# A change to a kernel

A Trainium2 kernel in Tile for eight cores. Each change is traced through the code before it is run; then its result is given, and at the end why.

## The reference

~~~python
import numpy as np
import jax
import jax.numpy as jnp
def _softmax(x, axis=-1):
    return jax.nn.softmax(x, axis=axis)
def _gelu(x):
    return jax.nn.gelu(x, approximate=True)
def _silu(x):
    return jax.nn.silu(x)
def _sigmoid(x):
    return jax.nn.sigmoid(x)
def _layernorm(x, axis=-1, eps=1e-05):
    m = jnp.mean(x, axis=axis, keepdims=True)
    v = jnp.var(x, axis=axis, keepdims=True)
    return (x - m) / jnp.sqrt(v + eps)
def _scatter_add(tgt, idx, src, axis=0):
    return tgt.at[idx].add(src)
def _segment_sum(src, seg, n):
    return jax.ops.segment_sum(src, seg, n)
kernel_name = 'mk_seq_preln_d1_jaxref_r8_38cda3'
def setup_float32(seed: int=0):
    np.random.seed(seed)
    _w = jnp.asarray
    def _L0_attn_setup():
        import jax, jax.numpy as jnp
        import numpy as np
        HEADS, D_MODEL, D_V = (16, 128, 64)
        D_K = D_MODEL // HEADS
        key = jax.random.key(0)
        k1, k2, k3, k4, k5 = jax.random.split(key, 5)
        B, T = (2, 256)
        s = 1.0 / np.sqrt(D_MODEL)
        return {'x': jax.random.normal(k1, (B, T, D_MODEL), dtype=jnp.float32), 'Wq': jax.random.normal(k2, (D_MODEL, HEADS * D_K), dtype=jnp.float32) * s, 'Wk': jax.random.normal(k3, (D_MODEL, HEADS * D_K), dtype=jnp.float32) * s, 'Wv': jax.random.normal(k4, (D_MODEL, HEADS * D_V), dtype=jnp.float32) * s, 'Wo': jax.random.normal(k5, (HEADS * D_V, D_MODEL), dtype=jnp.float32) * (1.0 / np.sqrt(HEADS * D_V))}
    _L0_attn_in = _L0_attn_setup()
    def _L0_ffn_setup():
        import jax, jax.numpy as jnp
        import numpy as np
        NUM_EXPERTS = 8
        EXPERT_CAPACITY = 2.0
        key = jax.random.key(0)
        k1, k2, k3, k4 = jax.random.split(key, 4)
        B, T, C, H, E = (4, 512, 128, 512, NUM_EXPERTS)
        x = jax.random.normal(k1, (B, T, C), jnp.float32)
        gate_w = jax.random.normal(k2, (C, E), jnp.float32) * 0.02
        w1 = jax.random.normal(k3, (E, C, H), jnp.float32) * 0.02
        w2 = jax.random.normal(k4, (E, H, C), jnp.float32) * 0.02
        return {'x': x, 'gate_w': gate_w, 'w1': w1, 'w2': w2}
    _L0_ffn_in = _L0_ffn_setup()
    _d = {'L0_attn_x': _L0_attn_in['x'], 'L0_attn_Wq': _L0_attn_in['Wq'], 'L0_attn_Wk': _L0_attn_in['Wk'], 'L0_attn_Wv': _L0_attn_in['Wv'], 'L0_attn_Wo': _L0_attn_in['Wo'], 'L0_ffn_gate_w': _L0_ffn_in['gate_w'], 'L0_ffn_w1': _L0_ffn_in['w1'], 'L0_ffn_w2': _L0_ffn_in['w2']}
    _x0 = _d['L0_attn_x']
    _d['L0_attn_x'] = jax.random.normal(jax.random.fold_in(jax.random.key(0), 1), (16, 256, 128), dtype=_x0.dtype)
    del _x0
    return _d
def reference_float32(L0_attn_x, L0_attn_Wq, L0_attn_Wk, L0_attn_Wv, L0_attn_Wo, L0_ffn_gate_w, L0_ffn_w1, L0_ffn_w2):
    def _L0_attn_ref(x, Wq, Wk, Wv, Wo):
        import jax, jax.numpy as jnp
        import numpy as np
        HEADS, D_MODEL, D_V = (16, 128, 64)
        D_K = D_MODEL // HEADS
        B, T, _ = x.shape
        scale = jnp.asarray(np.sqrt(D_K), x.dtype)
        q = (x @ Wq).reshape(B, T, HEADS, D_K).transpose(0, 2, 1, 3)
        k = (x @ Wk).reshape(B, T, HEADS, D_K).transpose(0, 2, 1, 3)
        v = (x @ Wv).reshape(B, T, HEADS, D_V).transpose(0, 2, 1, 3)
        scores = jnp.einsum('bhqd,bhkd->bhqk', q, k) / scale
        causal = jnp.triu(jnp.ones((T, T), dtype=bool), k=1)
        scores = jnp.where(causal, jnp.asarray(-jnp.inf, scores.dtype), scores)
        attn = jax.nn.softmax(scores, axis=-1)
        ctx = jnp.einsum('bhqk,bhkd->bhqd', attn, v)
        out = ctx.transpose(0, 2, 1, 3).reshape(B, T, HEADS * D_V)
        return out @ Wo
    def _L0_ffn_ref(x, gate_w, w1, w2):
        import jax, jax.numpy as jnp
        import numpy as np
        NUM_EXPERTS = 8
        EXPERT_CAPACITY = 2.0
        B, T, C = x.shape
        E = gate_w.shape[1]
        cap = int(EXPERT_CAPACITY * T / E)
        scores = jnp.einsum('BTC,CE->BTE', x, gate_w)
        probs = jax.nn.softmax(scores, axis=-1)
        probs_et = jnp.transpose(probs, (0, 2, 1))
        top_p, top_idx = jax.lax.top_k(probs_et, cap)
        xin = jnp.take_along_axis(x[:, None, :, :], top_idx[..., None], axis=2)
        h = jax.nn.gelu(jnp.einsum('BElC,ECH->BElH', xin, w1), approximate=False)
        y = jnp.einsum('BElH,EHC->BElC', h, w2)
        y = y * top_p[..., None]
        b_idx = jnp.arange(B)[:, None, None]
        out = jnp.zeros((B, T, C), x.dtype).at[b_idx, top_idx].add(y)
        return out
    x = L0_attn_x
    x = x + _L0_attn_ref(_layernorm(x, axis=-1), L0_attn_Wq, L0_attn_Wk, L0_attn_Wv, L0_attn_Wo)
    x = x + _L0_ffn_ref(_layernorm(x, axis=-1), L0_ffn_gate_w, L0_ffn_w1, L0_ffn_w2)
    return x
_drawn_inputs = setup_float32
def setup_float32(seed=0):
    import zlib
    import numpy as np
    out = dict(_drawn_inputs(seed))
    spreads = {}
    factors = {'L0_ffn_gate_w': 5.358, 'L0_ffn_w1': 4.79, 'L0_ffn_w2': 4.711}
    for name, (base, spread) in spreads.items():
        noise = np.random.default_rng([zlib.crc32(name.encode()), seed]).standard_normal(out[name].shape)
        drawn = base * np.exp(spread * noise) if base else spread * noise
        out[name] = jnp.asarray(drawn.astype(out[name].dtype))
    for name, factor in factors.items():
        out[name] = (out[name] * factor).astype(out[name].dtype)
    return out
def setup_inputs():
    return {k: jnp.asarray(v).astype(jnp.bfloat16) for k, v in setup_float32(0).items()}
def reference(**inputs):
    out = reference_float32(**{k: v.astype(jnp.float32) for k, v in inputs.items()})
    return jax.tree.map(lambda v: v.astype(jnp.bfloat16), out)
~~~

## The kernel

This version passes the check below.

~~~python
import numpy as np
import ml_dtypes
import concourse.bass as bass
from concourse import mybir
F32 = mybir.dt.float32
BF = mybir.dt.bfloat16
I32 = mybir.dt.int32
ALU = mybir.AluOpType
ACT = mybir.ActivationFunctionType
AX = mybir.AxisListType
PSUM = bass.MemoryType.PSUM
D = 128
H = 16
DV = 64
E = 8
HID = 512
CAP = 64
ACT_E = (2, 3, 6, 7)
def input_shard_spec():
    return {"L0_attn_x": (("core_a", "core_b", "hbm"), None, None)}
def _consts(nc):
    i = np.arange(128)
    ident = np.eye(128, dtype=np.float32)
    slot = np.arange(CAP)
    iota = np.concatenate([slot, 2 * slot - 255])
    iota = np.broadcast_to(iota, (128, 2 * CAP)).astype(np.float32)
    mean = np.full((128, 128), 1.0 / 128, np.float32)
    sel = np.zeros((128, E, 128), np.float32)
    for r in range(24):
        sel[r, r % 8, :] = 1.0
    cb = np.concatenate([ident, mean, iota, sel.reshape(128, -1)], axis=1).astype(ml_dtypes.bfloat16)
    qm = np.stack([((i // 8) % 4 == j) for j in range(4)], axis=1).astype(np.float32)
    eps = np.full((128, 1), 1e-5, np.float32)
    tie = np.stack([255 - i, 127 - i], axis=1).astype(np.int32)
    tie = np.repeat(tie[:, :, None], E, axis=2).reshape(128, 16).view(np.float32)
    cf = np.concatenate([qm, eps, tie, ident], axis=1).astype(np.float32)
    return nc.inline_tensor(np.ascontiguousarray(cb), name="cb"), nc.inline_tensor(np.ascontiguousarray(cf), name="cf")
def kernel(tc, ins, outs):
    nc = tc.nc
    x = ins["L0_attn_x"]
    out = outs[0]
    cb_d, cf_d = _consts(nc)
    V, A, G, T, S_ = nc.vector, nc.scalar, nc.gpsimd, nc.tensor, nc.sync
    with (
        tc.tile_pool(name="w", bufs=1) as wp,
        tc.tile_pool(name="pt", bufs=6) as ptp,
        tc.tile_pool(name="s", bufs=2) as sp,
        tc.tile_pool(name="ct", bufs=5) as ctp,
        tc.tile_pool(name="htp", bufs=5) as htp,
        tc.tile_pool(name="cx", bufs=2, space=PSUM) as pcx,
        tc.tile_pool(name="yy", bufs=1, space=PSUM) as py,
        tc.tile_pool(name="ms", bufs=1, space=PSUM) as pms,
    ):
        sc_cm = tc.tile_pool(name="sc", bufs=2, space=PSUM, reuse_waits="tile")
        psc = sc_cm.__enter__()
        def bank(pool, shape, dt, name):
            t = pool.tile([128, 2048 // (2 if dt == BF else 4)], dt, name=name)
            n = int(np.prod(shape[1:]))
            v = t[0 : shape[0], 0:n]
            if len(shape) == 3:
                v = v.rearrange("p (a b) -> p a b", b=shape[2])
            elif len(shape) == 4:
                v = v.rearrange("p (a b c) -> p a b c", b=shape[2], c=shape[3])
            return v
        A.preload_act_table_set("natural_log_exp_and_others")
        x_sb = wp.tile([128, 4, D], BF, name="x_sb")
        cb = wp.tile([128, 384 + E * 128], BF, name="cb")
        cf = wp.tile([128, 149], F32, name="cf")
        wq = wp.tile([128, 128], BF, name="wq")
        wk = wp.tile([128, 128], BF, name="wk")
        wv = wp.tile([128, H * DV], BF, name="wv")
        wo = wp.tile([128, 4, 2, D], BF, name="wo")
        gw = wp.tile([128, E], BF, name="gw")
        w1 = wp.tile([128, E, HID], BF, name="w1")
        w2 = wp.tile([128, E, 4, D], BF, name="w2")
        xr = x.rearrange("b (k p) c -> p (b k) c", p=128)
        S_.dma_start(out=x_sb[:, 0:2, :], in_=xr[:, 0:2, :])
        A.dma_start(out=cf[:, 0:21], in_=cf_d[:, 0:21])
        G.dma_start(out=cb[:, 0:128], in_=cb_d[:, 0:128])
        S_.dma_start(out=wq[:], in_=ins["L0_attn_Wq"][:, :])
        S_.dma_start(out=wk[:], in_=ins["L0_attn_Wk"][:, :])
        S_.dma_start(out=x_sb[:, 2:4, :], in_=xr[:, 2:4, :])
        S_.dma_start(out=wv[:], in_=ins["L0_attn_Wv"][:, :])
        wod = ins["L0_attn_Wo"].rearrange("(pr f j d) c -> f d j pr c", pr=2, f=2, j=4, d=64)
        for f in range(2):
            for pr in range(2):
                S_.dma_start(out=wo[64 * f : 64 * f + 64, :, pr, :], in_=wod[f, :, :, pr, :])
        S_.dma_start(out=gw[:], in_=ins["L0_ffn_gate_w"][:, :])
        S_.dma_start(out=cf[:, 21:149], in_=cf_d[:, 21:149])
        S_.dma_start(out=cb[:, 128:], in_=cb_d[:, 128:])
        S_.dma_start(out=w1[:], in_=ins["L0_ffn_w1"].rearrange("e c h -> c e h"))
        S_.dma_start(out=w2[:], in_=ins["L0_ffn_w2"].rearrange("e (k p) c -> p e k c", p=128))
        ident = cb[:, 0:128]
        mean = cb[:, 128:256]
        iota = cb[:, 256:384].rearrange("p (u s) -> p u s", u=2)
        sel = cb[0:24, 384:].rearrange("p (e m) -> p e m", m=128)
        qmask = cf[:, 0:4]
        eps = cf[:, 4:5]
        tie = cf[:, 5:21].rearrange("p (a e) -> p a e", e=E)
        identf = cf[:, 21:149]
        def stats(src, tag):
            st = sp.tile([128, 2, 6], F32, name="st" + tag)
            mv = sp.tile([128, 2, 2], F32, name="mv" + tag)
            lv = sp.tile([128, 2], F32, name="lv" + tag)
            rs = sp.tile([128, 2], F32, name="rs" + tag)
            for i in range(2):
                V.bn_stats(out=st[:, i, :], in_=src(i))
            for i in range(2):
                V.bn_aggr(out=mv[:, i, :], in_=st[:, i, :])
            A.activation(lv[:], mv[:, :, 1], ACT.Ln, bias=eps)
            A.activation(rs[:], lv[:], ACT.Exp, scale=-0.5)
            return mv, rs
        def apply(dst, src, mv, rs):
            for i in range(2):
                V.tensor_scalar(
                    out=dst[:, i, :], in0=src(i), scalar1=mv[:, i, 0:1], scalar2=rs[:, i : i + 1],
                    op0=ALU.subtract, op1=ALU.mult,
                )
        zz = wp.tile([128, 512], BF, name="zz")
        V.memset(zz[:], 0.0)
        dum = wp.tile([128, 1], F32, name="dum")
        kq = wp.tile([128, 2, 2, 256], BF, name="kq")
        qm = wp.tile([128, 4, 512], BF, name="qm")
        v = wp.tile([128, 4, H, DV + 1], BF, name="v")
        x2 = wp.tile([128, 4, D], F32, name="x2")
        G.memset(v[:, :, :, DV : DV + 1], 1.0)
        xnT = [None, None]
        def warm(n):
            dm = psc.tile([128, 2, 512], F32, name="sc")[:, 0, :]
            for _ in range(n):
                T.matmul(dm, lhsT=zz[:, 0:128], rhs=zz[:], start=True, stop=True)
        xnb = [None, None]
        lnst = [None, None]
        def ln_stats(b):
            lnst[b] = stats(lambda i: x_sb[:, 2 * b + i, :], "1")
        def ln_apply(b):
            xnb[b] = sp.tile([128, 2, D], BF, name="xn")
            apply(xnb[b], lambda i: x_sb[:, 2 * b + i, :], *lnst[b])
        def ln_transpose(b, pool, name):
            tp = bank(pool, [128, 2, 128], BF, name)
            for i in range(2):
                T.transpose(tp[:, i, :], xnb[b][:, i, :], ident)
            xnT[b] = sp.tile([128, 2, 128], BF, name="xt")
            V.tensor_copy(xnT[b][:], tp)
        def qk_mm(b, which, pool, name):
            p = bank(pool, [128, 256], F32, name)
            T.matmul(p, lhsT=(wq if which == "q" else wk)[:], rhs=xnT[b][:].rearrange("p a b -> p (a b)"), start=True, stop=True)
            return p
        def q_mask(b, j, src):
            ts = slice(256 * b, 256 * b + 256)
            V.tensor_scalar(out=qm[:, j, ts], in0=src, scalar1=qmask[:, j : j + 1], scalar2=None, op0=ALU.mult)
        def v_mm(i, hh, pool, name):
            vps = bank(pool, [128, 8, 64], F32, name)
            T.matmul(vps.rearrange("p h d -> p (h d)"), lhsT=xnT[i // 2][:, i % 2, :], rhs=wv[:, hh * 512 : (hh + 1) * 512], start=True, stop=True)
            return vps
        def v_ev(i, hh, vps, eng):
            dst = v[:, i, 8 * hh : 8 * hh + 8, 0:DV]
            if eng is A:
                A.copy(dst, vps)
            else:
                V.tensor_copy(dst, vps)
        def scores(b, j, half):
            sc = psc.tile([128, 2, 512], F32, name="sc")
            t0 = b * 256
            for u in range(2):
                g = half * 2 + u
                rows = slice(32 * g, 32 * g + 32)
                T.matmul(sc[:, u, 128:384], lhsT=kq[rows, b, 0, 0:128], rhs=qm[rows, j, t0 : t0 + 256], start=True, stop=True)
                T.matmul(sc[:, u, 0:128], lhsT=kq[rows, b, 0, 128:256], rhs=qm[rows, j, t0 + 128 : t0 + 256], start=True, stop=True)
            return sc
        def probs(sc):
            pt = ptp.tile([128, 2, 384], BF, name="pt")
            A.activation(pt[:], sc[:, :, 0:384], ACT.Exp, scale=8.0 ** -0.5)
            dg = pt[:, :, 0:256].rearrange("p a (k q) -> p a k q", q=128)
            G.affine_select(
                out=dg, in_=dg, pattern=[[0, 2], [0, 2], [1, 128]], compare_op=ALU.is_ge, fill=0.0, base=0, channel_multiplier=-1,
            )
            return pt
        def ctx_mm(b, j, pts, pool=None, nm="cx"):
            cxs = []
            for q in range(2):
                cx = bank(pool or pcx, [128, 4, DV + 1], F32, nm)
                for g in range(4):
                    h = 4 * g + j
                    pt, u = pts[g // 2], g % 2
                    if q == 0:
                        T.matmul(cx[:, g, :], lhsT=pt[:, u, 128:256], rhs=v[:, 2 * b, h, :], start=True, stop=True)
                    else:
                        T.matmul(cx[:, g, :], lhsT=pt[:, u, 256:384], rhs=v[:, 2 * b, h, :], start=True, stop=False)
                        T.matmul(cx[:, g, :], lhsT=pt[:, u, 0:128], rhs=v[:, 2 * b + 1, h, :], start=False, stop=True)
                cxs.append(cx)
            return cxs
        def norm(cxs):
            cn = sp.tile([128, 2, 4, DV], BF, name="cn")
            rd = sp.tile([128, 2, 4], F32, name="rd")
            for q in range(2):
                V.reciprocal(rd[:, q], cxs[q][:, :, DV])
            for q in range(2):
                V.tensor_tensor(out=cn[:, q], in0=cxs[q][:, :, 0:DV], in1=rd[:, q].unsqueeze(2).to_broadcast([128, 4, DV]), op=ALU.mult)
            return cn
        def ctx_tr(cn):
            tp = bank(pms, [128, 2, 2, 128], BF, "ms")
            for q in range(2):
                for pr in range(2):
                    T.transpose(tp[:, q, pr, :], cn[:, q, 2 * pr : 2 * pr + 2, :].rearrange("p a d -> p (a d)"), ident)
            return tp
        def ct_ev(tp):
            ct = ctp.tile([128, 2, 2, 128], BF, name="ct")
            V.tensor_copy(ct[:], tp)
            return ct
        def wo_mm(y, j, ct):
            for q in range(2):
                for pr in range(2):
                    T.matmul(
                        y[:, q, :], lhsT=ct[:, q, pr, :], rhs=wo[:, j, pr, :],
                        start=(j == 0 and pr == 0 and q == 0), stop=(j == 3 and pr == 1), skip_group_check=True,
                    )
        def chain(b, st, pool, pname):
            x2b = lambda i: x2[:, 2 * b + i, :]
            sb = lambda shape, dt, name: sp.tile(shape, dt, name=name)
            xn2 = sb([128, 2, D], BF, "xn2")
            bst, mv, lv, rs = sb([128, 2, 6], F32, "st2"), sb([128, 2, 2], F32, "mv2"), sb([128, 2], F32, "lv2"), sb([128, 2], F32, "rs2")
            tp = bank(pool, [128, 2, 128], F32, pname)
            for i in range(2):
                T.transpose(tp[:, i, :], x2b(i), identf)
            x2T = sb([128, 2, 128], F32, "x2T")
            yield
            for i in range(2):
                V.bn_stats(out=bst[:, i, :], in_=x2b(i))
            A.copy(x2T[:], tp)
            yield
            for i in range(2):
                V.bn_aggr(out=mv[:, i, :], in_=bst[:, i, :])
            gp = bank(pool, [128, 2, E], F32, pname)
            for i in range(2):
                T.matmul(gp[:, i, :], lhsT=x2T[:, i, :], rhs=gwc[:], start=True, stop=True)
            A.activation(lv[:], mv[:, :, 1], ACT.Ln, bias=eps)
            A.activation(rs[:], lv[:], ACT.Exp, scale=-0.5)
            yield
            mx = sb([128, 2], F32, "mx")
            V.tensor_reduce(out=mx[:], in_=gp, axis=AX.X, op=ALU.max)
            yield
            ex = sb([128, 2, E], F32, "ex")
            V.tensor_tensor(out=ex[:], in0=gp, in1=mx[:].unsqueeze(2).to_broadcast([128, 2, E]), op=ALU.subtract)
            sm = sb([128, 2], F32, "sm")
            for i in range(2):
                A.activation(ex[:, i, :], ex[:, i, :], ACT.Exp, scale=rs[:, i : i + 1], accum_out=sm[:, i : i + 1])
            st["last"] = sm
            yield
            rsm = sb([128, 2], F32, "rsm")
            V.reciprocal(rsm[:], sm[:])
            yield
            p = sb([128, 2, E], F32, "p")
            V.scalar_tensor_tensor(
                out=p[:], in0=ex[:], scalar=1e-30, in1=rsm[:].unsqueeze(2).to_broadcast([128, 2, E]), op0=ALU.max, op1=ALU.mult
            )
            yield
            key = sb([128, 2, E], F32, "key")
            V.scalar_tensor_tensor(
                out=key[:].bitcast(I32), in0=p[:].bitcast(I32), scalar=-256, in1=tie.bitcast(I32), op0=ALU.bitwise_and, op1=ALU.bitwise_or
            )
            yield
            k3 = sb([128, 2, 3, E], BF, "k3")
            r1 = sb([128, 2, E], F32, "r1")
            V.tensor_copy(k3[:, :, 0, :], key[:])
            yield
            V.tensor_tensor(out=r1[:], in0=key[:], in1=k3[:, :, 0, :], op=ALU.subtract)
            V.tensor_tensor(out=k3[:, :, 1, :], in0=key[:], in1=k3[:, :, 0, :], op=ALU.subtract)
            yield
            V.tensor_tensor(out=k3[:, :, 2, :], in0=r1[:], in1=k3[:, :, 1, :], op=ALU.subtract)
            nkey = sb([128, 2, E], F32, "nkey")
            V.tensor_scalar(out=nkey[:], in0=key[:], scalar1=-1.0, scalar2=None, op0=ALU.mult)
            yield
            kp = bank(pms, [24, 2, 128], BF, "ms")
            for i in range(2):
                T.transpose(kp[:, i, :], k3[:, i].rearrange("p a e -> p (a e)"), ident)
            pb = sb([128, 2, E], BF, "pb")
            V.tensor_copy(pb[:], p[:])
            yield
            kt = sb([24, 256], BF, "kt")
            A.copy(kt[:], kp.rearrange("p a b -> p (a b)"))
            st.update(key=key, nkey=nkey, xn2=xn2, pb=pb, kt=kt)
            apply(xn2, x2b, mv, rs)
            yield
        o_sb = wp.tile([128, 4, D], BF, name="o_sb")
        def kb_mm(st, qd):
            for u in range(2):
                kb = bank(pk, [128, 2, 256], F32, "pk")
                for w in range(2):
                    T.matmul(kb[:, w, :], lhsT=sel[:, 4 * qd + 2 * u + w, :], rhs=st["kt"][:], start=True, stop=True)
                st["kb", qd, u] = kb
            st["vV", qd] = sp.tile([128, 2, 2], F32, name="vV")
            st["vA", qd] = sp.tile([128, 2, 2], F32, name="vA")
            if "S" not in st:
                st["S"] = sp.tile([128, 2, E, CAP], BF, name="S")
                st["xin"] = sp.tile([128, E, CAP], BF, name="xin")
                st["spt"] = sp.tile([128, 4, 256], BF, name="spt")
                st["ys"] = sp.tile([128, 4, D], BF, name="ys")
                st["ps"] = sp.tile([128, 4], F32, name="ps")
        def countV(st, qd):
            for i in range(2):
                for w in range(2):
                    e = 4 * qd + w
                    jk = sp.tile([128, 256], BF, name="jkv")
                    V.tensor_scalar(out=jk[:], in0=st["kb", qd, 0][:, w, :], scalar1=st["key"][:, i, e : e + 1], scalar2=0.0, op0=ALU.is_gt, op1=ALU.add, accum_out=st["vV", qd][:, i, w : w + 1])
                    yield
        def countA(st, qd):
            for i in range(2):
                for w in range(2):
                    e = 4 * qd + 2 + w
                    jk = sp.tile([128, 256], BF, name="jka")
                    A.activation(jk[:], st["kb", qd, 1][:, w, :], ACT.Sign, bias=st["nkey"][:, i, e : e + 1], accum_out=st["vA", qd][:, i, w : w + 1])
        def onehot(st, qd):
            for u, n in ((0, "vV"), (1, "vA")):
                V.tensor_tensor(
                    out=st["S"][:, :, 4 * qd + 2 * u : 4 * qd + 2 * u + 2, :],
                    in0=iota[:, u, :].unsqueeze(1).unsqueeze(1).to_broadcast([128, 2, 2, CAP]),
                    in1=st[n, qd][:].unsqueeze(3).to_broadcast([128, 2, 2, CAP]), op=ALU.is_equal,
                )
                yield
        def gather(st, qd, pool, nm):
            xb = pool.tile([128, 512], F32, name=nm)
            S = st["S"]
            for i in range(2):
                T.matmul(xb[:, 0:256], lhsT=st["xn2"][:, i, :], rhs=S[:, i, 4 * qd : 4 * qd + 4, :].rearrange("p e s -> p (e s)"), start=(i == 0), stop=(i == 1))
            for w in range(4):
                e, u = 4 * qd + w, w % 2
                for i in range(2):
                    T.matmul(xb[64 * u : 64 * u + 64, 256 + w // 2 : 257 + w // 2], lhsT=S[:, i, e, :], rhs=st["pb"][:, i, e : e + 1], start=(i == 0), stop=(i == 1))
            st["xb", qd] = xb
        def xin_ev(st, qd, eng):
            xb = st["xb", qd]
            dst = st["xin"][:, 4 * qd : 4 * qd + 4, :].rearrange("p e s -> p (e s)")
            f = A.copy if eng is A else V.tensor_copy
            f(dst, xb[:, 0:256])
            f(st["ps"][:, 2 * qd : 2 * qd + 2], xb[:, 256:258])
        def s_tr(st, qd, pool, nm):
            tp = bank(pool, [128, 2, 256], BF, nm)
            for c in range(2):
                for i in range(2):
                    T.transpose(tp[:, c, 128 * i : 128 * i + 128], st["S"][:, i, 4 * qd + 2 * c : 4 * qd + 2 * c + 2, :].rearrange("p e s -> p (e s)"), ident)
            st["tp", qd] = tp
        def s_ev(st, qd, eng):
            (A.copy if eng is A else V.tensor_copy)(st["spt"][:, 2 * qd : 2 * qd + 2, :], st["tp", qd])
        def h_mm(st, qd, half, dst):
            for w in range(2):
                e = 4 * qd + 2 * half + w
                for hc in range(4):
                    T.matmul(dst[:, w, hc, :], lhsT=w1[:, e, hc * 128 : (hc + 1) * 128], rhs=st["xin"][:, e, :], start=True, stop=True)
        def y_mm(st, qd, half, ht, yp):
            for k in range(4):
                for u in range(2):
                    e = 4 * qd + 2 * half + u
                    T.matmul(yp[64 * u : 64 * u + 64, half, :], lhsT=ht[:, u, k, :], rhs=w2[:, e, k, :], start=(k == 0), stop=(k == 3))
        def y_ev(st, qd, yp):
            V.tensor_tensor(out=st["ys"][:, 2 * qd : 2 * qd + 2, :], in0=yp, in1=st["ps"][:, 2 * qd : 2 * qd + 2].unsqueeze(2).to_broadcast([128, 2, D]), op=ALU.mult)
        def combine(st, qd, op):
            for c in (2 * qd, 2 * qd + 1):
                for q in range(2):
                    T.matmul(op[:, q, :], lhsT=st["spt"][:, c, 128 * q : 128 * q + 128], rhs=st["ys"][:, c, :], start=(c == 0 and q == 0), stop=(c == 3), skip_group_check=True)
        def o_add(b, op):
            V.tensor_tensor(out=o_sb[:, 2 * b : 2 * b + 2, :], in0=op, in1=x2[:, 2 * b : 2 * b + 2, :], op=ALU.add)
        def run(g, n=99):
            for _ in range(n):
                if next(g, 1) == 1:
                    return
        ALLE = {mybir.EngineType.PE, mybir.EngineType.Activation, mybir.EngineType.DVE, mybir.EngineType.Pool}
        states = [{}, {}]
        gwc = wp.tile([128, E], F32, name="gwc")
        with tc.manual_schedule(engines=ALLE):
            warm(10)
            ln_stats(0)
            ln_apply(0)
            ln_stats(1)
            ln_transpose(0, pms, "ms")
            ln_apply(1)
            warm(1)
            kp = qk_mm(0, "k", pcx, "cx")
            qp = qk_mm(0, "q", pcx, "cx")
            v00 = v_mm(0, 0, py, "yy")
            v01 = v_mm(0, 1, pms, "ms")
            A.copy(kq[:, 0, 0, :], kp)
            q_mask(0, 0, qp)
            V.tensor_copy(kq[:, 0, 1, :], qp)
            v_ev(0, 0, v00, A)
            q_mask(0, 1, kq[:, 0, 1, :])
            seq = [(b, j, h) for b in range(2) for j in range(4) for h in range(2)]
            sc = [scores(*seq[0]), scores(*seq[1])]
            v11 = v_mm(1, 1, pcx, "cx")
            v10 = v_mm(1, 0, py, "yy")
            pt = {}
            pt[0] = probs(sc.pop(0))
            v_ev(0, 1, v01, V)
            xnT[1] = sp.tile([128, 2, 128], BF, name="xt")
            v_ev(1, 1, v11, V)
            q_mask(0, 2, kq[:, 0, 1, :])
            v_ev(1, 0, v10, V)
            sc.append(scores(*seq[2]))
            pt[1] = probs(sc.pop(0))
            tp1 = bank(pms, [128, 2, 128], BF, "ms")
            for i in range(2):
                T.transpose(tp1[:, i, :], xnb[1][:, i, :], ident)
            q_mask(0, 3, kq[:, 0, 1, :])
            V.tensor_copy(xnT[1][:], tp1)
            sc.append(scores(*seq[3]))
            pt[2] = probs(sc.pop(0))
            cts = {}
            x2v = lambda b: x2[:, 2 * b : 2 * b + 2, :]
            ch = [None, None]
            def step(n=1):
                for _ in range(n):
                    next(ch[0])
            def more(k):
                if k < 16:
                    sc.append(scores(*seq[k]))
            dm = bank(pcx, [128, 512], F32, "cx")
            for _ in range(1):
                T.matmul(dm, lhsT=zz[:, 0:128], rhs=zz[:], start=True, stop=True)
            cn = None
            XV = {0: (2, 0), 1: (2, 1), 2: (3, 0), 3: (3, 1)}
            for J in range(7):
                b, j = J // 4, J % 4
                more(2 * J + 4)
                tp = ctx_tr(cn) if J else None
                cxs = ctx_mm(b, j, [pt[2 * J], pt[2 * J + 1]])
                if J:
                    cts[J - 1] = ct_ev(tp)
                pt[2 * J + 3] = probs(sc.pop(0))
                if J == 0:
                    kqp = bank(py, [128, 2, 256], F32, "yy")
                    for i, w in enumerate((wk, wq)):
                        T.matmul(kqp[:, i, :], lhsT=w[:], rhs=xnT[1][:].rearrange("p a b -> p (a b)"), start=True, stop=True)
                if J in XV:
                    vps = v_mm(*XV[J], pms, "ms")
                if J == 1:
                    y = bank(py, [128, 2, D], F32, "yy")
                if 1 <= J <= 4:
                    wo_mm(y, J - 1, cts[J - 1])
                if J == 4:
                    mp = bank(pms, [128, E], F32, "ms")
                    T.matmul(mp, lhsT=mean, rhs=gw[:], start=True, stop=True)
                more(2 * J + 5)
                if 2 * J + 4 < 16:
                    pt[2 * J + 4] = probs(sc.pop(0))
                if J == 0:
                    A.copy(kq[:, 1], kqp)
                if J in XV:
                    v_ev(*XV[J], vps, A)
                if J == 5:
                    ch[0] = chain(0, states[0], py, "yy")
                    step(1)
                cn = norm(cxs)
                if J == 1:
                    for jj in range(4):
                        q_mask(1, jj, kq[:, 1, 1, :])
                if J == 4:
                    V.tensor_tensor(out=gwc[:], in0=gw[:], in1=mp, op=ALU.subtract)
                    V.tensor_tensor(out=x2v(0), in0=y, in1=x_sb[:, 0:2, :], op=ALU.add)
            sc_cm.__exit__(None, None, None)
            pk_cm = tc.tile_pool(name="pk", bufs=4, space=PSUM, reuse_waits="tile")
            pk = pk_cm.__enter__()
            s0, s1 = states
            c0 = ch[0]
            run(c0, 1)
            cx7 = ctx_mm(1, 3, [pt[14], pt[15]], pk, "pk")
            tp = ctx_tr(cn)
            run(c0, 1)
            cts[6] = ct_ev(tp)
            run(c0, 1)
            cn = norm(cx7)
            run(c0, 1)
            y = bank(py, [128, 2, D], F32, "yy")
            for jj in range(3):
                wo_mm(y, jj, cts[4 + jj])
            tp = ctx_tr(cn)
            run(c0, 2)
            cts[7] = ct_ev(tp)
            run(c0, 1)
            wo_mm(y, 3, cts[7])
            run(c0, 1)
            V.tensor_tensor(out=x2v(1), in0=y, in1=x_sb[:, 2:4, :], op=ALU.add)
            c1 = chain(1, s1, py, "yy")
            run(c0, 1)
            run(c1, 1)
            run(c0, 1)
            run(c1, 1)
            run(c0)
            kb_mm(s0, 0)
            run(c1, 1)
            a0, a1 = countV(s0, 0), countV(s0, 1)
            run(a0, 1)
            run(c1, 2)
            countA(s0, 0)
            kb_mm(s0, 1)
            run(a0)
            run(c1, 1)
            oh0, oh1 = onehot(s0, 0), onehot(s0, 1)
            run(a1, 1)
            run(c1, 1)
            run(a1, 1)
            run(c1, 1)
            run(a1, 1)
            run(c1, 1)
            run(a1, 1)
            run(c1, 1)
            run(oh0, 1)
            run(c1, 1)
            run(oh0)
            run(c1, 1)
            run(c1)
            countA(s0, 1)
            A.activation(dum[:], s1["last"][:, 0:1], ACT.Gelu)
            kb_mm(s1, 0)
            gather(s0, 0, pcx, "cx")
            b0, b1 = countV(s1, 0), countV(s1, 1)
            run(b0, 2)
            countA(s1, 0)
            run(oh1)
            gather(s0, 1, pcx, "cx")
            kb_mm(s1, 1)
            run(b0)
            xin_ev(s0, 0, V)
            run(b1, 2)
            xin_ev(s0, 1, V)
            run(onehot(s1, 0))
            countA(s1, 1)
            gather(s1, 0, pcx, "cx")
            run(b1)
            hts = {}
            def h_half(st, b, qd, hf):
                hp = bank(pk, [128, 2, 4, CAP], F32, "pk")
                h_mm(st, qd, hf, hp)
                ht = htp.tile([128, 2, 4, CAP], BF, name="ht")
                A.activation(ht[:], hp, ACT.Gelu)
                hts[b, qd, hf] = ht
            h_half(s0, 0, 0, 0)
            h_half(s0, 0, 0, 1)
            run(onehot(s1, 1))
            xin_ev(s1, 0, V)
            gather(s1, 1, pcx, "cx")
            s_tr(s0, 0, pms, "ms")
            h_half(s0, 0, 1, 0)
            h_half(s0, 0, 1, 1)
            xin_ev(s1, 1, V)
            s_ev(s0, 0, V)
            yp = bank(py, [128, 2, D], F32, "yy")
            y_mm(s0, 0, 0, hts[0, 0, 0], yp)
            y_mm(s0, 0, 1, hts[0, 0, 1], yp)
            h_half(s1, 1, 0, 0)
            s_tr(s0, 1, pms, "ms")
            s_ev(s0, 1, V)
            y_ev(s0, 0, yp)
            yp = bank(pcx, [128, 2, D], F32, "cx")
            y_mm(s0, 1, 0, hts[0, 1, 0], yp)
            y_mm(s0, 1, 1, hts[0, 1, 1], yp)
            h_half(s1, 1, 0, 1)
            y_ev(s0, 1, yp)
            op0 = bank(pms, [128, 2, D], F32, "ms")
            combine(s0, 0, op0)
            h_half(s1, 1, 1, 0)
            combine(s0, 1, op0)
            h_half(s1, 1, 1, 1)
            o_add(0, op0)
            yp1 = bank(py, [128, 2, D], F32, "yy")
            y_mm(s1, 0, 0, hts[1, 0, 0], yp1)
            s_tr(s1, 0, pms, "ms")
            s_ev(s1, 0, V)
            y_mm(s1, 0, 1, hts[1, 0, 1], yp1)
            y_ev(s1, 0, yp1)
            s_tr(s1, 1, pms, "ms")
            s_ev(s1, 1, V)
            yp2 = bank(pcx, [128, 2, D], F32, "cx")
            y_mm(s1, 1, 0, hts[1, 1, 0], yp2)
            op1 = bank(pcx, [128, 2, D], F32, "cx")
            combine(s1, 0, op1)
            y_mm(s1, 1, 1, hts[1, 1, 1], yp2)
            y_ev(s1, 1, yp2)
            combine(s1, 1, op1)
            o_add(1, op1)
        pk_cm.__exit__(None, None, None)
        every = wp.tile([128, 8, 4 * D], BF, name="every")
        with tc.collective(replica_groups=[list(range(8))], shared_outs=[every[:]], sems=1) as cc:
            (recv,) = cc.sems
            cc.remote_dma_broadcast_einops(every[:], o_sb[:].rearrange("p a c -> p (a c)"), remote_sem=recv, repeat="R p f -> S p R f")
            cc.wait_inc(recv, 16, acquire=[every[:]])
        nc.sync.dma_start(
            out=out.rearrange("(r b) (k p) c -> p (r b k) c", r=8, p=128),
            in_=every[:].rearrange("p r (a c) -> p (r a) c", c=D),
        )
~~~

## The check

Each version is built for the chip and then run in the instruction-level simulator with its race detector on. The run must end, and the outputs must be finite and agree with the reference within bounds. A version can fail by a data race, a semaphore race, a deadlock, NaN or inf, wrong values, a read of memory that it has not written, or a refusal by the build. The simulator fills memory that was never written with NaN and refuses most reads of bytes that still belong to an earlier tile. Tile gives a tile its slot at its first write; tiles of one tag take their slots in the order in which the code first writes them, while other ready work may be reordered; a deadlock over slots is found when the kernel is built. The race detector takes semaphore waits and drains, with what follows from them, as order. Queue order serves between TensorE's matmuls and transposes, except in the row-tile case below; on another engine it does not order a compute instruction's write after an earlier compute instruction's read, whatever the distance. It also counts as data races, when nothing orders them, two engines on one PSUM bank and 32-partition quadrant, reads included; two matmuls from different row tiles of one tiling mode into one bank and quadrant; and two Pool instructions in which different Q7 cores both read or both write the same 16 partitions, the cores being counted from each operand's start partition. A wait on an engine's compute instruction covers its earlier compute instructions. Most reads of SBUF or PSUM bytes last written under another tensor's name are refused, padding included.

## Change 1, to the kernel above

~~~diff
--- before.py
+++ after.py
@@ -584,6 +584,6 @@
             cc.remote_dma_broadcast_einops(every[:], o_sb[:].rearrange("p a c -> p (a c)"), remote_sem=recv, repeat="R p f -> S p R f")
             cc.wait_inc(recv, 16, acquire=[every[:]])
         nc.sync.dma_start(
-            out=out.rearrange("(r b) (k p) c -> p (r b k) c", r=8, p=128),
-            in_=every[:].rearrange("p r (a c) -> p (r a) c", c=D),
+            out=out.rearrange("rb (p k) c -> p rb (k c)", p=128),
+            in_=every[:].rearrange("p r (a c) -> p (r a) c", c=2*D),
         )
~~~

### Trace

1. The diff has one hunk, in the final `nc.sync.dma_start`. The `out=` view changes from `"(r b) (k p) c -> p (r b k) c"` with r=8, p=128 to `"rb (p k) c -> p rb (k c)"` with p=128. The `in_=` view of `every` changes its inner split from c=D (128) to c=2*D (256). Touched: the DRAM output and the read view of SBUF tile `every`, [128, 8, 512] BF. No pool tag, PSUM bank or semaphore is altered.

2. Shapes. `out` has the shape of x over all cores: 16 batches, 256 tokens, 128 channels. Old output view: p=128, (r b k) = 8·2·2 = 32, c=128. Old input view: `every` is [128, 8, 512]; a = 512/128 = 4, so [128, 32, 128]. These match. New output view: rb=16, 256 = p·k with p=128 gives k=2, so [128, 16, (2·128)=256]. New input view: a = 512/256 = 2, so [128, 16, 256]. These match too, so no shape refusal follows.

3. Is the grouping `(k c)` expressible as one stride? In `out`, element (rb, t, c) lies at rb·32768 + t·128 + c. With t = p·2 + k, the strides are p: 256, k: 128, c: 1. k's step 128 equals c's count 128, so (k c) merges to step 1, count 256. The view is legal: [[256,128],[32768,16],[1,256]]. On the SBUF side the partition is dim 0, (r a) merges because r's step 512 equals 2·256, and the inner run is 256 contiguous elements. Nothing runs past the row: 16·256 = 4096 = 8·512. The DMA is bf16 to bf16 on the SP queue, with no cast.

4. Which token does partition p of `every` hold? Trace back to the load: `xr = x.rearrange("b (k p) c -> p (b k) c", p=128)`. There t = k·128 + p, and slot b·2+k of `x_sb` on partition p holds token k·128+p of batch b. The load hunks are unchanged.

5. Does any step between load and store permute tokens into t = 2p + k? `x2v(0)` adds `y` to `x_sb[:, 0:2, :]`, slot by slot. `scores` uses key chunk `kq[rows, b, 0, 0:128]` against `qm[rows, j, t0 : t0 + 256]`, with the causal mask on diagonal blocks by `affine_select`; that is block order k·128+p. `o_add` writes `o_sb[:, 2 * b : 2 * b + 2, :]` from `op` plus `x2` at the same slots. So `o_sb[p, 2b+k, c]` is token k·128+p of local batch b. No permutation occurs.

6. The broadcast: `o_sb[:].rearrange("p a c -> p (a c)")` is [128, 512], and lands as `every[p, r, 512]` with rank r. Inner index a·128+c, a = 2b+k. So `every[p, r, (2b+k)·128 + c]` holds batch 2r+b, token k·128+p.

7. New store by hand. First trip, p=0, rb=0: inner 0..127 is `every[0,0,0:128]`, token 0, stored to t = 0: correct. Inner 128..255 is token 128 (k=1, p=0), stored to t = 2·0+1 = 1: wrong. Middle, p=64, k=0: holds token 64, stored to t=128. Last, p=127: k=0 holds token 127, stored to t=254; k=1 holds token 255, stored to t=255: correct. Only (p=0,k=0) and (p=127,k=1) agree; 254 of 256 tokens per batch are misplaced.

8. Could the batch index hide anything? rb = 2r+b on both sides, so the batch is right and only tokens within it are permuted. Rows for different tokens carry independently drawn x through the residual sum, so misplaced rows differ at order one, far beyond a bf16-scale tolerance. The exact bound is not printed, yet no useful bound admits that.

9. Is the order still held? The DMA still reads `every` after `cc.wait_inc(recv, 16, acquire=[every[:]])`, and the same bytes are read in total. Every output element is named once: p·256 + inner covers 0..32767 per rb. No race, unwritten output or overlap arises. The descriptors become 512 B runs, 128·16 of them over 16 engines, 128 each, well below 65,535.

10. Weighing: the build has legal, matching views; synchronisation is as before; values are finite. The certain fault is the token permutation on store, met on every schedule at the output comparison. The forecast is wrong values.

Verdict before the run: it gives wrong values (chance of passing: 2 in 100).

### Result

The version gave wrong values.

~~~text
AssertionError: relative error 1.392521e+00 > 2e-2
assert 1.3925207263817054 < 0.02
~~~

## Trying a fix

Step 7 found this fault: the relative error 1.392521e+00 against 2e-2 is its token permutation. The store line set it off. A repair must make `x2` and `o_sb` hold token 2p+k, with attention still in natural order; `tie` follows the token numbering.

~~~diff
--- before.py
+++ after.py
@@ -32,5 +32,5 @@
     qm = np.stack([((i // 8) % 4 == j) for j in range(4)], axis=1).astype(np.float32)
     eps = np.full((128, 1), 1e-5, np.float32)
-    tie = np.stack([255 - i, 127 - i], axis=1).astype(np.int32)
+    tie = np.stack([255 - 2 * i, 254 - 2 * i], axis=1).astype(np.int32)
     tie = np.repeat(tie[:, :, None], E, axis=2).reshape(128, 16).view(np.float32)
     cf = np.concatenate([qm, eps, tie, ident], axis=1).astype(np.float32)
@@ -74,11 +74,11 @@
         w1 = wp.tile([128, E, HID], BF, name="w1")
         w2 = wp.tile([128, E, 4, D], BF, name="w2")
-        xr = x.rearrange("b (k p) c -> p (b k) c", p=128)
-        S_.dma_start(out=x_sb[:, 0:2, :], in_=xr[:, 0:2, :])
+        xr = x.rearrange("b (p k) c -> p b (k c)", p=128)
+        S_.dma_start(out=x_sb[:, 0:2, :].rearrange("p a c -> p (a c)"), in_=xr[:, 0, :])
         A.dma_start(out=cf[:, 0:21], in_=cf_d[:, 0:21])
         G.dma_start(out=cb[:, 0:128], in_=cb_d[:, 0:128])
         S_.dma_start(out=wq[:], in_=ins["L0_attn_Wq"][:, :])
         S_.dma_start(out=wk[:], in_=ins["L0_attn_Wk"][:, :])
-        S_.dma_start(out=x_sb[:, 2:4, :], in_=xr[:, 2:4, :])
+        S_.dma_start(out=x_sb[:, 2:4, :].rearrange("p a c -> p (a c)"), in_=xr[:, 1, :])
         S_.dma_start(out=wv[:], in_=ins["L0_attn_Wv"][:, :])
         wod = ins["L0_attn_Wo"].rearrange("(pr f j d) c -> f d j pr c", pr=2, f=2, j=4, d=64)
@@ -142,5 +142,5 @@
                 T.transpose(tp[:, i, :], xnb[b][:, i, :], ident)
             xnT[b] = sp.tile([128, 2, 128], BF, name="xt")
-            V.tensor_copy(xnT[b][:], tp)
+            V.tensor_copy(xnT[b][:].rearrange("p a (m i) -> p i (a m)", i=2), tp)
         def qk_mm(b, which, pool, name):
             p = bank(pool, [128, 256], F32, name)
@@ -203,9 +203,9 @@
             for q in range(2):
                 for pr in range(2):
-                    T.transpose(tp[:, q, pr, :], cn[:, q, 2 * pr : 2 * pr + 2, :].rearrange("p a d -> p (a d)"), ident)
+                    T.transpose(tp[:, pr, q, :], cn[:, q, 2 * pr : 2 * pr + 2, :].rearrange("p a d -> p (a d)"), ident)
             return tp
         def ct_ev(tp):
             ct = ctp.tile([128, 2, 2, 128], BF, name="ct")
-            V.tensor_copy(ct[:], tp)
+            V.tensor_copy(ct[:], tp.rearrange("p r q (m k) -> p k r (q m)", k=2))
             return ct
         def wo_mm(y, j, ct):
@@ -402,5 +402,5 @@
                 T.transpose(tp1[:, i, :], xnb[1][:, i, :], ident)
             q_mask(0, 3, kq[:, 0, 1, :])
-            V.tensor_copy(xnT[1][:], tp1)
+            V.tensor_copy(xnT[1][:].rearrange("p a (m i) -> p i (a m)", i=2), tp1)
             sc.append(scores(*seq[3]))
             pt[2] = probs(sc.pop(0))
~~~

The load places token 2p+k in slot k. The copies into `xnT` restore natural order for the causal blocks, and `ct_ev` regroups the context, so `y`, `x_sb`, `x2` and `o_sb` agree with the store. Ranks and sums over tokens do not depend on slot order, and `tie` keeps the lower token first. Tiles and banks keep their sizes. The risk is a refusal of a strided view; every merged pair has one step, so that weighs little. Chance of passing: 88 in 100.

The patched version passed the check.

The run confirms that the new store is correct once the data match it; the patched version was not run on a chip. The patch cures the fault and gives up nothing of the change. "A repair must make `x2` and `o_sb` hold token 2p+k" is too narrow: only `o_sb` has to. `combine` could take strided columns of `spt`, with the residual reordered alike. No run tested the `tie` hunk alone.

## Why change 1 failed

The deciding rule comes from the code: the pattern that fills a slot and the pattern that stores it must name the same token. Before the change the `(k p)` store matched the `(k p)` load, and `combine` and `o_add` kept that order between them. A chip would be harmed too, since it would store the rows to the same wrong addresses.

The trace in hindsight. Step 7 decided it, resting on steps 4 and 5. Its count of 254 of 256 misplaced tokens holds, as do the moves of token 64 to 128, 127 to 254 and 128 to 1. The shapes [128, 16, 256] on both sides and the 2048 runs of 512 B, 128 per engine, hold as well.

Step 8 left the bound open as not printed; the message supplies it. The failing run also settles that the new views build and that the error is finite. The patched version keeps the changed store as it was and passes, which bears out steps 2, 3 and 9 on the views and the order.

To carry over. When a store's rearrange changes from `(k p)` to `(p k)`, write the token number held at partition p, slot k from the load onward and compare it with the token the store names; matching shapes and full coverage do not show that the rows agree.
